# A change to a kernel

A Trainium2 kernel in raw Bass. Each change is traced through the code before it is run; then its result is given, and at the end why.

## The inputs

From the reference program:

~~~python
kernel_name = 'mk_gps_d1_gnn_r8_c3a2b9'
~~~

The reference program's inputs, by name, type and shape:

~~~text
x: float32 [384, 1024]
src: int32 [6144]
dst: int32 [6144]
edge_type_5: int32 [6144]
L0_gnn_edge_type_weights: float32 [4]
L0_gnn_wq: float32 [1024, 1024]
L0_gnn_bq: float32 [1024]
L0_gnn_wk: float32 [1024, 1024]
L0_gnn_bk: float32 [1024]
L0_gnn_wv: float32 [1024, 1024]
L0_gnn_bv: float32 [1024]
L0_gnn_wiq: float32 [1024, 1024]
L0_gnn_biq: float32 [1024]
L0_gnn_wik: float32 [1024, 1024]
L0_gnn_bik: float32 [1024]
L0_gnn_wiv: float32 [1024, 1024]
L0_gnn_biv: float32 [1024]
L0_gnn_wo: float32 [1024, 1024]
L0_gnn_bo: float32 [1024]
L0_mix_Wq: float32 [1024, 1024]
L0_mix_Wk: float32 [1024, 1024]
L0_mix_Wv: float32 [1024, 1024]
L0_mix_Wo: float32 [1024, 1024]
L0_mix_Wf: float32 [256, 64]
L0_ffn_Wr: float32 [1024, 8]
L0_ffn_br: float32 [8]
L0_ffn_W1: float32 [8, 1024, 2048]
L0_ffn_b1: float32 [8, 2048]
L0_ffn_W2: float32 [8, 2048, 1024]
L0_ffn_b2: float32 [8, 1024]
~~~

## The kernel

This version passes the check below. Parts that the changes do not touch are left out, as marked.

~~~python
from contextlib import ExitStack
import concourse.bass as bass
from concourse import mybir
F32 = mybir.dt.float32
F32R = mybir.dt.float32r
BF16 = mybir.dt.bfloat16
I32 = mybir.dt.int32
U32 = mybir.dt.uint32
ALU = mybir.AluOpType
ACT = mybir.ActivationFunctionType
AX = mybir.AxisListType
P = 128
N = 384
NT = N // P
DM = 1024
KT = DM // P
H = 16
HD = DM // H
FD = 256
E = 6144
EB = 3
ET = E // P // EB
NE = 8
DF = 2048
FT = DF // P
SLOTS = P
ROUNDS = -(-N // SLOTS)
PASSES = NE + 1
ALL_PASSES = PASSES + (ROUNDS - 1) * NE
ZERO_BLOCKS = 3
EPS = 1e-5
NEG = -1e30
SCALE = HD ** -0.5
PIECE = KT * P
UNIT = 2 * PIECE
RAW = 4
TURN = 2 * RAW
SPLIT = 4
AHEAD = 3
BANKS = 4
TURNS = 11
C = TURNS * ZERO_BLOCKS * P // NE
LAYER_PIECES = TURNS * TURN
PAIRS = TURN
T_V, V2, T_Q, Q2, T_K, K2, OUT = (PAIRS + 2 * TURN + i * TURN for i in range(7))
WIDE = {k for first, count in ((0, 4), (V2, 4), (OUT, 8)) for k in range(first, first + 2 * count, 2)}
EDGE_FIRST = T_V + 6
UNITS = 16
F_TURNS = UNITS // RAW
F_PIECES = 2 * UNITS
UP = 3
EDGE_STEPS = 26
EDGE_SLOTS = 8 * EB
MASK_STEPS = 14
PRE = 4
def build(nc, x, edges, etw, bias, wall, wf, wr, br, wffn, bffn, yrows, out):
    rows = yrows
    b_dram = nc.dram_tensor("b_dram", (3, NE * 3 * KT, P), BF16, kind="Internal").ap()
    with ExitStack() as ctx:
        def sb(name, shape, dt=F32):
            return ctx.enter_context(nc.sbuf_tensor(name, shape, dt))
        def sem(name):
            return ctx.enter_context(nc.semaphore(name))
        bank = [ctx.enter_context(nc.psum_tensor(f"bank{i}", [P, 512], F32)) for i in range(2 * BANKS)]
        raw = sb("raw", [P, RAW, UNIT])
        whi = sb("whi", [P, SPLIT, PIECE], F32R)
        wlo = sb("wlo", [P, SPLIT, PIECE], F32R)
# ... lines 68 to 70 left out
        dense = sb("dense", [P, 3 * KT, N])
# ... lines 72 to 82 left out
        biases = sb("biases", [P, 7 * KT])
# ... lines 84 to 107 left out
        mo_t = mo[:, :].rearrange("p (t d) -> p t d", t=NT)
        dflat = dense[:, :, :].rearrange("p k n -> p (k n)")
        free_d = dflat[:, 2 * KT * N:3 * KT * N]
        qf = [free_d[:, i * 2 * N:(i + 1) * 2 * N].rearrange("p (f n) -> p f n", f=2) for i in range(2)]
        kf = [free_d[:, (2 + i) * 2 * N:(3 + i) * 2 * N].rearrange("p (t f) -> p t f", t=NT) for i in range(2)]
        prob = [free_d[:, i * NT * N:(i + 1) * NT * N].rearrange("p (t n) -> p t n", t=NT) for i in range(2)]
        ecol = free_d[:, 0:3 * ET]
        ekey = free_d[:, 48:48 + ET]
        eval_ = free_d[:, 64:64 + ET]
        edup = free_d[:, 80:80 + ET]
        epow = free_d[:, 96:96 + ET]
        escale = free_d[:, 112:113]
        ejunk = free_d[:, 128:256]
        kb = free_d[:, 256:768].rearrange("p (b n) -> p b n", b=4)
        node_iota = free_d[:, 768:768 + N]
        hot_s = free_d[:, 1152:1152 + 2 * N].bitcast(BF16).rearrange("p (b n) -> p b n", b=4)
        hot_d = free_d[:, 1920:1920 + 2 * N].bitcast(BF16).rearrange("p (b n) -> p b n", b=4)
        ecol_i = free_d[:, 2688:2688 + EB * 3 * ET].bitcast(I32).rearrange("p (b c) -> p b c", b=EB)
        zero16 = free_d[:, 2832:2832 + N // 2].bitcast(BF16)
        tab, tmp, diag = free_d[:, 0:N], free_d[:, N:2 * N], free_d[:, 2 * N:2 * N + P]
        b_turn = dflat[:, 0:3 * P].bitcast(BF16).rearrange("p (n i c) -> p n i c", n=3, i=2)
        ones32 = dflat[:, 3 * P:4 * P]
        b_part16 = [dflat[:, 4 * P + n * 96:4 * P + (n + 1) * 96].bitcast(BF16) for n in range(3)]
        b_part = [dflat[:, 2 * DM + n * 192:2 * DM + (n + 1) * 192] for n in range(3)]
        b_left = dflat[:, 2 * DM + 576:2 * DM + 768]
        bo_diag = dflat[:, DM:2 * DM].rearrange("p (j n) -> p j n", j=KT)
        v_flat = v_tok[:, :, :, :].rearrange("p t h d -> p (t h d)")
        norm = sb("norm", [P, 2, N])
        qk = [t_all[:, i * 4 * N:(i + 1) * 4 * N].rearrange("p (m a n) -> p m a n", m=2, a=2) for i in range(2)]
# ... lines 137 to 150 left out
        in_edges = sem("in_edges")
# ... lines 152 to 155 left out
        used = sem("used")
        evicted = sem("evicted")
        v_full = sem("v_full")
        v_done = sem("v_done")
        v2_full = sem("v2_full")
        v2_done = sem("v2_done")
        x2_full = sem("x2_full")
        bo_ready = sem("bo_ready")
        bo_full = sem("bo_full")
        bo_added = sem("bo_added")
        biv_ready = sem("biv_ready")
        ones_ready = sem("ones_ready")
        edge_consts = sem("edge_consts")
        kb_ready = sem("kb_ready")
        hot_s_ready = sem("hot_s_ready")
        t_hi_done = sem("t_hi_done")
        dve_seq = sem("dve_seq")
        act_seq = sem("act_seq")
        var_ready = sem("var_ready")
        std_ready = sem("std_ready")
        xn_ready = sem("xn_ready")
        gp_full = sem("gp_full")
        gp_act = sem("gp_act")
        gp_dve = sem("gp_dve")
        hi_copy = sem("hi_copy")
        a_ready = sem("a_ready")
        wf_split = sem("wf_split")
# ... lines 183 to 185 left out
        mo_lo = sem("mo_lo")
        ekey_ready = sem("ekey_ready")
        ekey_turned = sem("ekey_turned")
        edup_done = sem("edup_done")
        hots_ready = sem("hots_ready")
        hots_used = sem("hots_used")
# ... lines 192 to 232 left out
        b_out = sem("b_out")
# ... lines 234 to 259 left out
        def gp_bank(name, i):
            return bank[BANKS + gp[name, i] % BANKS]
        def gp_take(eng, name, i):
            n = gp[name, i] - BANKS
            if n >= 0:
                eng.wait_ge(gp_act if gp_by[n] == "act" else gp_dve, gp_by[:n + 1].count(gp_by[n]))
        def gp_wait(eng, name, i):
            eng.wait_ge(gp_full, gp[name, i] + 1)
# ... lines 268 to 270 left out
        starts = [k for k in range(LAYER_PIECES) if k - 1 not in WIDE]
        def width(k):
            return 2 if k in WIDE else 1
        def ahead(k):
            before = starts[starts.index(k) - 1] if k else 0
            return [n for n in starts if before < n + width(n) - SPLIT <= k]
        def part(k):
            return raw[:, (k // 2) % RAW, (k % 2) * PIECE:(k % 2 + width(k)) * PIECE]
        def ring(m, k):
            return m[:, k % SPLIT:k % SPLIT + width(k), :].rearrange("p a n -> p (a n)")
        def take(eng, n):
# ... lines 282 to 289 left out
            elif n - 4 < KT:
                eng.wait_ge(evicted, n - 4 + 1)
            elif n - 4 < KT + 2 * NT:
                eng.wait_ge(v2_done, n - 4 - KT + 1)
            else:
                eng.wait_ge(evicted, n - 4 - 2 * NT + 1)
        def ring_bank(n):
            return bank[2 + n] if n < 4 else bank[(2 + n) % 4]
        def feature(h, i):
            b = gp_bank("feat", 4 * h + i)
            if i < 2:
                return qf[h % 2][:, i, :], b[:, 0:N]
            if i == 2:
                return kf[h % 2][:, 0:2, :], b[:, :].rearrange("p (t f) -> p t f", t=2)
            return kf[h % 2][:, 2, :], b[:, 0:FD]
        block = ctx.enter_context(nc.Block())
        @block.sync
        def _(sp):
            for t in range(NT):
                sp.dma_start(x_tok[:, t, :], x[t]).then_inc(in_x[t], 16)
            for dst, src in ((biases[:, :], bias), (wr_sb[:, :, :], wr), (br_sb[:, :], br), (etw_sb[:, :], etw),
                             (wf_sb[0:HD, :], wf), (wf_sb[HD:P, :], wf), (bffn_sb[:, :], bffn.rearrange("p e g -> p (e g)"))):
                sp.dma_start(dst, src).then_inc(in_small, 16)
            sp.wait_ge(consts, 1)
            def fetch(n):
                sp.wait_ge(lo_done, 2 * n + 2)
                dst = raw[:, n % RAW, :]
                quarter = dst.rearrange("p (j n) -> p j n", j=4)
                k = 2 * n
                if k < PAIRS or V2 <= k < T_Q:
                    first, m = (8, n) if k < PAIRS else (32, n - V2 // 2)
                    for i in range(2):
                        src = wall[first + m // 2 * 2 + i].rearrange("p (f h n) -> p f h n", f=2, h=2)
                        sp.dma_start(quarter[:, 2 * i:2 * i + 2, :], src[:, :, m % 2, :]).then_inc(raw_in[n % RAW], 16)
                elif k < T_V:
                    c = n - PAIRS // 2
                    for i in range(2):
                        sp.dma_start(dst[:, i * PIECE:(i + 1) * PIECE],
                                     wall[4 * i + c // 2][:, c % 2 * PIECE:(c % 2 + 1) * PIECE]).then_inc(raw_in[n % RAW], 16)
                elif k < OUT:
                    first = 28 if k < V2 else 12 + (k - T_Q) // TURN * 4
                    sp.dma_start(dst, wall[first + n % 4]).then_inc(raw_in[n % RAW], 32)
                else:
                    m = n - OUT // 2
                    src = wall[36 + m // 4 * 4:40 + m // 4 * 4].rearrange("j p (w h n) -> p j w h n", w=2, h=2)
                    sp.dma_start(quarter, src[:, :, m // 2 % 2, m % 2, :]).then_inc(raw_in[n % RAW], 32)
            for n in range(LAYER_PIECES // 2):
                fetch(n)
                if n < TURNS * ZERO_BLOCKS:
                    sp.dma_start(rows[n * P:(n + 1) * P, :].rearrange("p (a n) -> p a n", a=4),
                                 zero[:, :].rearrange("p (a n) -> p a n", a=1).to_broadcast([P, 4, 256])).then_inc(zeroed, 16)
            def unit(g, u, e):
                sp.wait_ge(lo_done, g * F_PIECES + LAYER_PIECES + 2 * u + 2)
                dst = raw[:, u % RAW, :].rearrange("p (j n) -> p j n", j=4)
                if u < 8:
                    for i in range(2):
                        src = wffn[bass.ds(e * UNITS + u // 2 * 2 + i, 1)].rearrange("a p (f h n) -> (a p) f h n", f=2, h=2)
                        sp.dma_start(dst[:, 2 * i:2 * i + 2, :], src[:, :, u % 2, :]).then_inc(raw_in[u % RAW], 16)
                else:
                    src = wffn[bass.ds(e * UNITS + u // 4 * 4, 4)].rearrange("j p (q n) -> p j q n", q=4)
                    sp.dma_start(dst, src[:, :, u % 4, :]).then_inc(raw_in[u % RAW], 32)
            def expert(g, e, e_next):
                for u in range(PRE, UNITS):
                    unit(g, u, e)
                    if u == UNITS // 2:
                        sp.wait_ge(x_turned, 2 * g + 2)
                        sp.dma_start(x_slot, rows[bass.ds((g + 1) * SLOTS, SLOTS), :]).then_inc(x_in, 16)
                for u in range(PRE):
                    unit(g + 1, u, e_next)
            sp.wait_ge(b_out, 32)
            sp.wait_ge(av_done, KT)
            sp.dma_start(b16, b_dram.rearrange("n (e g) p -> (n e) (g p)", e=NE)).then_inc(b_in, 16)
            for u in range(PRE):
                unit(0, u, 0)
            with sp.Fori(0, NE - 1) as g:
                expert(g, g, g + 1)
            sp.wait_ge(routed, 1)
            busiest = sp.value_load(extra[0:1, 0:1], min_val=0, max_val=NE - 1)
            more = sp.value_load(over[0:1, 0:1], min_val=0, max_val=1)
# ... lines 369 to 375 left out
            for t in range(NT):
                sp.wait_ge(fin, t + 1)
                sp.dma_start(out[t], x_tok[:, t, :]).then_inc(stored, 16)
            sp.wait_ge(stored, 16 * NT)
        @block.gpsimd
        def _(pool):
# ... lines 382 to 412 left out
            def expert(g, e):
                pool.wait_ge(biased, g + 1)
                pool.tensor_copy(pick[:, :], picks[:, bass.ds(e, 1)].to_broadcast([P, P])).then_inc(pick_ready, 1)
            for h in range(H + 4):
                if h < H:
                    pool.wait_ge(qf_hi, h + 1)
                    pool.tensor_tensor(qf_s[h % 2][:, 1, :, :], qf[h % 2], qf_s[h % 2][:, 0, :, :].bitcast(F32), ALU.subtract).then_inc(qf_lo, 1)
                if h % 2 == 1 and h >= 5:
                    c = (h - 5) // 2
                    pool.wait_ge(mix_done, 2 * c + 2)
                    pool.wait_ge(norm_inv, 2 * c + 2)
                    pool.tensor_tensor(moT[:, c, :], moT[:, c, :], norm[:, c % 2, :], ALU.mult).then_inc(mix_norm, 1)
                if h == H:
                    pool.wait_ge(qf_lo, H)
                    pool.wait_ge(kv_full, H)
                    pool.iota(node_iota, pattern=[[1, N]], base=0, channel_multiplier=0,
                              allow_small_or_imprecise_dtypes=True).then_inc(edge_consts, 1)
                    pool.memset(zero16, 0.0).then_inc(edge_consts, 1)
                    for i in range(ET):
                        last = pool.memset(epow[:, i:i + 1], 2.0 ** (4 * i - 38))
                    last.then_inc(edge_consts, 1)
                    pool.memset(escale, 2.0 ** -120).then_inc(edge_consts, 1)
                    pool.dma_start(ecol_i, edges).then_inc(in_edges, 16)
            es = ecol[:, 0:ET]
            for m in range(EB):
                for j in range(4):
                    pool.wait_ge(ekey_ready, m + 1)
                    if m + j:
                        pool.wait_ge(ekey_turned, 4 * m + j)
                    for i in range(4):
                        last = pool.tensor_copy(kb[:, i, :], ekey[:, 4 * j + i:4 * j + i + 1].to_broadcast([P, P]))
                    last.then_inc(kb_ready, 1)
                for j in range(4):
                    if m + j:
                        pool.wait_ge(hots_used, 4 * m + j)
                    for i in range(4):
                        c = 4 * j + i
                        last = pool.tensor_scalar(hot_s[:, i, :], node_iota, es[:, c:c + 1], None, ALU.is_equal)
                    last.then_inc(hot_s_ready, 1)
            def split2_lo(c):
                for m in range(2):
                    pool.wait_ge(qk_hi, 2 * KT + 2 * c + m + 1)
                    pool.tensor_tensor(qk2[c % 2][:, m, 1, :], dense[:, m * KT + c, :], qk2[c % 2][:, m, 0, :].bitcast(F32), ALU.subtract)\
                        .then_inc(qk_lo, 1)
            split2_lo(0)
            for h in range(H + 4):
                if h % 2 == 0 and h // 2 + 1 < KT:
                    split2_lo(h // 2 + 1)
                if h % 2 == 1 and h >= 5:
                    c = (h - 5) // 2
                    pool.wait_ge(av_hi, c + 1)
# ... lines 464 to 470 left out
            pool.wait_ge(routed, 1)
            pool.wait_ge(zeroed, 16 * TURNS * ZERO_BLOCKS)
            for c in range(2):
                for t in range(NT):
                    pool.indirect_dma_start(out=rows, out_offset=bass.IndirectOffsetOnAxis(ap=posi[:, c, t:t + 1].bitcast(U32), axis=0),
                                            in_=mo_t[:, t, :], in_offset=None).then_inc(scattered, 16)
            with pool.Fori(0, PASSES) as g:
                expert(g, g)
# ... lines 479 to 489 left out
        def _(act):
            seq = [0]
            def link(ins):
                seq[0] += 1
                ins.then_inc(act_seq, 1)
                act.wait_ge(act_seq, seq[0])
            def hi(k):
                if k % 2 == 0:
                    act.wait_ge(raw_in[(k // 2) % RAW], (k // TURN + 1) * 32)
                act.wait_ge(used, k + width(k))
                act.activation(ring(whi, k), part(k), ACT.Copy).then_inc(hi_done, width(k))
            def v_out(o):
                for t in range(NT):
                    if t < NT - 1:
                        act.wait_ge(v_full, (NT - 1) * o + t + 1)
                    else:
                        act.wait_ge(used, 4 * o + 4 + SPLIT)
                    act.activation(v_tok[:, t, H // 2 * o:H // 2 * (o + 1), 0:HD],
                                   bank[NT * o + t][:, :].rearrange("p (h d) -> p h d", d=HD), ACT.Copy).then_inc(v_done, 1)
            def qk_high(c, m):
                if c >= 2:
                    act.wait_ge(gp_full, gp["feat", 8 * (c - 2) + 7] + 1)
                act.wait_ge(used, PAIRS + 2 * c + m + 1 + SPLIT)
                act.activation(qk[c % 2][:, m, 0, :], bank[2 + m][:, 0:N], ACT.Copy).then_inc(qk_hi, 1)
            def t_high(first, n, j, b):
                act.wait_ge(used, first + j + 1 + SPLIT)
                act.activation(T_hi[:, j, :], ring_bank(n)[:, 0:N], ACT.Identity,
                               bias=biases[:, b * KT + j:b * KT + j + 1]).then_inc(t_hi_done, 1)
            act.wait_ge(var_ready, 1)
            act.activation(small[:, 8:8 + NT], small[:, 4:4 + NT], ACT.Sqrt).then_inc(std_ready, 1)
# ... lines 520 to 538 left out
            for i in range(2):
                w = min(P, NE * 3 * KT - i * P)
                act.dma_start(b_dram[:, i * P:i * P + w, :].rearrange("n r p -> r n p"), b_turn[0:w, :, i, :]).then_inc(b_out, 16)
            hi(6)
            v_out(0)
# ... lines 544 to 551 left out
            def kv_high(g):
                own, other = (slice(HD * (p % 2), HD * (p % 2) + HD) for p in (g, g + 1))
                b = bank[0][:, 0:2 * (HD + 1)].rearrange("p (f d) -> p f d", f=2)
                act.wait_ge(kv_full, g + 1)
                if g >= 2:
                    act.wait_ge(mix_full, g - 1)
                act.activation(kv[g % 2][:, 0, :, own], b[:, :, 0:HD], ACT.Copy)
                act.activation(kv[g % 2][:, 0, :, other], b[:, :, HD:HD + 1].to_broadcast([P, 2, HD]), ACT.Copy).then_inc(kv_hi, 1)
# ... lines 560 to 587 left out
            for k in starts:
# ... lines 589 to 596 left out
                elif k < T_Q:
                    o = (k - V2) // 4
                    if (k - V2) % 4 == 2:
                        for t in range(NT):
# ... lines 601 to 606 left out
                            act.activation(v_tok[:, t, H // 2 * o:H // 2 * (o + 1), 0:HD],
                                           ring_bank(KT + NT * o + t)[:, :].rearrange("p (h d) -> p h d", d=HD), ACT.Copy).then_inc(v2_done, 1)
                elif k < Q2:
                    t_high(T_Q, k - V2 + 2 * NT, k - T_Q, 0)
                elif T_K <= k < K2:
                    t_high(T_K, k - V2 + 2 * NT, k - T_K, 2)
            def split2_hi(c):
                if c >= 2:
                    act.wait_ge(sc_full, NT * (2 * (c - 2) + 2))
                for m in range(2):
                    act.activation(qk2[c % 2][:, m, 0, :], dense[:, m * KT + c, :], ACT.Copy).then_inc(qk_hi, 1)
            act.wait_ge(used, K2 + SPLIT)
            act.wait_ge(evicted, 5 * TURN)
            act.wait_ge(mix_full, H)
            act.wait_ge(mix_norm, KT)
# ... lines 622 to 660 left out
            def hi_f(g, u):
                act.wait_ge(raw_in[u % RAW], g * F_TURNS * 32 + (TURNS * 32 + (u // RAW + 1) * 32))
                act.wait_ge(used, g * F_PIECES + LAYER_PIECES + SPLIT + 2 * (u - UP))
                act.activation(hi_ring[u % RAW], raw[:, u % RAW, :], ACT.Copy).then_inc(hi_done, 2)
            act.wait_ge(used, LAYER_PIECES + SPLIT)
            for u in range(UP):
# ... lines 667 to 670 left out
            for i in range(KT):
                gp_wait(act, "xlT", i)
                act.activation(dense[:, i, :], gp_bank("xlT", i)[:, 0:N], ACT.Copy).then_inc(gp_act, 1)
            act.wait_ge(cent, 1)
            act.activation(rt[:, 1], rt[:, 0], ACT.Exp).then_inc(rexp, 1)
            def x_high(p):
                for j in range(2):
                    act.wait_ge(x_turned, 2 * p + j + 1)
                    act.activation(xt[:, 4 * j:4 * j + 4, 0, :], bank[6 + j][:, :].rearrange("p (k c) -> p k c", k=4), ACT.Copy).then_inc(x_hi, 1)
            def h_copy(g, b):
                act.wait_ge(used, g * F_PIECES + LAYER_PIECES + SPLIT + 4 * b + 4)
                act.activation(h_row[:, b % 2, :], bank[b % 2][:, :], ACT.Copy).then_inc(h_copied, 1)
            def h_high(g, b):
                act.wait_ge(h_turned, 4 * g + b + 1)
                act.activation(hid[:, 4 * b:4 * b + 4, 0, :], bank[4 + b % 2][:, :].rearrange("p (k c) -> p k c", k=4), ACT.Relu).then_inc(h_hi, 1)
            def y_store(g, i):
                act.wait_ge(used, g * F_PIECES + LAYER_PIECES + SPLIT + 24 + 8 * i)
                if i == 0:
                    act.wait_ge(y_in, g * 32 + 32)
                act.activation(y_row[:, i * 512:(i + 1) * 512], bank[2 + i][:, :], ACT.Copy).then_inc(y_copied, 1)
                act.wait_ge(y_copied, 2 * g + i + 3)
                act.dma_start(rows[bass.ds(g * SLOTS, SLOTS), i * 512:(i + 1) * 512], y_row[:, i * 512:(i + 1) * 512]).then_inc(y_in, 16)
            def expert(g):
                for u in range(UNITS):
                    if u in (2, 4, 6, 8):
                        h_copy(g, u // 2 - 1)
                    if u in (3, 5, 7, 9):
                        h_high(g, u // 2 - 1)
                    if u == 12:
                        y_store(g, 0)
                    if u == 14:
                        x_high(g + 1)
                    hi_f(g, u + UP)
                y_store(g, 1)
            act.sem_inc(y_copied, 2)
            act.sem_inc(y_in, 32)
            act.wait_ge(scattered, 16 * 2 * NT)
            act.dma_start(x_slot, rows[0:SLOTS, :]).then_inc(x_in, 16)
            x_high(0)
            with act.Fori(0, PASSES) as g:
# ... lines 711 to 720 left out
        def _(pe):
            def piece(k, dst, rhs_hi, rhs_lo):
                pe.wait_ge(lo_done, k + 1 + TURN)
                w_hi = ring(whi, k).rearrange("p (c o) -> p c o", c=KT)
                w_lo = ring(wlo, k).rearrange("p (c o) -> p c o", c=KT)
                for c in range(KT):
                    pe.matmul(dst, w_hi[:, c, :], rhs_hi[:, c, :], start=(c == 0), stop=False)
                    pe.matmul(dst, w_hi[:, c, :], rhs_lo[:, c, :], start=False, stop=False)
                    last = pe.matmul(dst, w_lo[:, c, :], rhs_hi[:, c, :], start=False, stop=(c == KT - 1))
                last.then_inc(used, 1)
            def wide(k, t, dst, x_hi, x_lo, first, last):
                pe.wait_ge(lo_done, k + 2 + TURN)
                w_hi = ring(whi, k).rearrange("p (j c n) -> p c j n", j=4, c=4)
                w_lo = ring(wlo, k).rearrange("p (j c n) -> p c j n", j=4, c=4)
                out4 = dst[:, :].rearrange("p (j n) -> p j n", j=4)
                tok = slice(t * P, (t + 1) * P)
                for c in range(4):
                    pe.matmul(out4, x_hi[:, c, tok], w_hi[:, c, :, :], start=(first and c == 0), stop=False)
                    pe.matmul(out4, x_hi[:, c, tok], w_lo[:, c, :, :], start=False, stop=False)
                    ins = pe.matmul(out4, x_lo[:, c, tok], w_hi[:, c, :, :], start=False, stop=(last and c == 3))
                return ins
# ... lines 742 to 824 left out
            def edge_slot(s):
                m, j = s // 8, s % 8
                if s == 0:
                    pe.wait_ge(edge_consts, 4)
                    pe.wait_ge(evicted, 4)
                    pe.wait_ge(gp_dve, gp_by[:gp["feat", 4 * H - 1] + 1].count("dve"))
                    for t in range(NT):
                        pe.matmul(bank[BANKS + t][:, 0:N], zero16[:, 0:P], zero16, start=True, stop=True)
                if j < 4:
                    pe.wait_ge(kb_ready, m * 4 + j + 1)
                    if m + j:
                        pe.wait_ge(edup_done, m * EDGE_STEPS + (8 + 4 * j if j else 0))
                    for i in range(4):
                        last = pe.transpose(bank[7][:, i * P:(i + 1) * P], kb[:, i, :], ident[:, :])
                    last.then_inc(ekey_turned, 1)
                else:
                    pe.wait_ge(hot_s_ready, m * 4 + j - 3)
                    pe.wait_ge(hots_ready, m * 4 + j - 3)
                    for i in range(4):
                        for t in range(NT):
                            last = pe.matmul(bank[BANKS + t][:, 0:N], hot_s[:, i, t * P:(t + 1) * P], hot_d[:, i, :],
                                             start=False, stop=True, skip_group_check=True)
                    last.then_inc(hots_used, 1)
            for k in starts:
                if k < PAIRS + 2 + H + 2 or k >= OUT:
                    continue
                if V2 <= k < T_Q:
                    o, kh = (k - V2) // 4, (k - V2) // 2 % 2
                    for t in range(NT):
                        n = KT + NT * o + t
                        if kh == 0:
                            take(pe, n)
                        if k == V2 and t == 0:
                            pe.wait_ge(evicted, KT)
                        ins = wide(k, t, ring_bank(n), T_hi[:, 4 * kh:4 * kh + 4], T_lo[:, 4 * kh:4 * kh + 4], kh == 0, kh == 1)
                        if t < NT - 1 and kh == 1:
                            ins.then_inc(v2_full, 1)
                    ins.then_inc(used, 2)
                else:
                    n = k - T_V if k < V2 else k - V2 + 2 * NT
                    take(pe, n)
                    if k == Q2 or k == K2:
                        pe.wait_ge(evicted, k - V2)
                    piece(k, ring_bank(n)[:, 0:N], *((A_hi, A_lo) if k < V2 or T_Q <= k < Q2 or T_K <= k < K2 else (T_hi, T_lo)))
                for e in range(width(k)):
                    if 0 <= k + e - EDGE_FIRST < EDGE_SLOTS:
                        edge_slot(k + e - EDGE_FIRST)
            pe.wait_ge(mask_read, NT)
            pe.wait_ge(evicted, 5 * TURN)
            pe.wait_ge(v2_done, 2 * NT)
            for h in range(H + 3):
                if h < H:
                    lo = HD * (h % 2)
                    q, kk = (qk2[h // 2 % 2][lo:lo + HD, m] for m in range(2))
                    pe.wait_ge(qk_lo, 2 * KT + 2 * (h // 2) + 2)
                    for t in range(NT):
                        if h >= 1:
                            pe.wait_ge(sc_done, NT * (h - 1) + t + 1)
                        for n, (q_part, k_part) in enumerate(((0, 0), (0, 1), (1, 0))):
                            last = pe.matmul(sc_bank[t][:, 0:N], q[:, q_part, t * P:(t + 1) * P], kk[:, k_part, :],
                                             start=(n == 0), stop=(n == 2))
# ... lines 886 to 939 left out
            def turn_x(p):
                pe.wait_ge(x_in, 16 * p + 16)
                for j in range(2):
                    for k in range(4):
                        last = pe.transpose(bank[6 + j][:, k * P:(k + 1) * P], x_slot[:, (4 * j + k) * P:(4 * j + k + 1) * P], ident[:, :])
                    last.then_inc(x_turned, 1)
            def turn_h(g, b):
                pe.wait_ge(h_copied, 4 * g + b + 1)
                if b >= 2:
                    pe.wait_ge(h_lo, 4 * g + b - 1)
                for k in range(4):
                    last = pe.transpose(bank[4 + b % 2][:, k * P:(k + 1) * P], h_row[:, b % 2, k * P:(k + 1) * P], ident[:, :])
                last.then_inc(h_turned, 1)
            def bias_row(b, col):
                return pe.matmul(bank[b][:, :], pick[0:3 * NE, :], b16[:, col:col + 512], start=True, stop=False)
            def unit(g, u, b, lhs, final):
                pe.wait_ge(lo_done, g * F_PIECES + LAYER_PIECES + TURN + 2 * u + 2)
                w_hi, w_lo = (m[u % RAW].rearrange("p (j c n) -> p c j n", j=4, c=4) for m in (hi_ring, lo_ring))
                for c in range(4):
                    for n, (x_part, w) in enumerate(((0, w_hi), (0, w_lo), (1, w_hi))):
                        last = pe.matmul(bank[b][:, :].rearrange("p (j n) -> p j n", j=4), lhs[:, c, x_part, :], w[:, c, :, :],
                                         start=False, stop=(final and c == 3 and n == 2))
                last.then_inc(used, 2)
# ... lines 963 to 995 left out
        def _(dve):
            seq = [0]
            def link(ins):
                seq[0] += 1
                ins.then_inc(dve_seq, 1)
                dve.wait_ge(dve_seq, seq[0])
            dve.sem_inc(lo_done, TURN)
            def lo(k):
                dve.wait_ge(hi_done, k + width(k))
                dve.tensor_tensor(ring(wlo, k), part(k), ring(whi, k).bitcast(F32), ALU.subtract).then_inc(lo_done, width(k))
            def normalize(n):
                mv = small[:, 12:12 + 2 * NT].rearrange("p (t a) -> p t a", a=2)
# ... lines 1008 to 1016 left out
                link(last)
                dve.tensor_scalar(small[:, 4:4 + NT], mv[:, :, 1], EPS, None, ALU.add).then_inc(var_ready, 1)
                dve.wait_ge(std_ready, n + 1)
                r = small[:, 0:NT]
# ... lines 1021 to 1044 left out
            dve.tensor_tensor(bo_diag, ident[:, :].rearrange("p (a n) -> p a n", a=1).to_broadcast([P, KT, P]),
                              biases[:, 6 * KT:7 * KT].rearrange("p (j a) -> p j a", a=1).to_broadcast([P, KT, P]), ALU.mult).then_inc(bo_ready, 1)
            dve.wait_ge(wf_split, 1)
            dve.tensor_tensor(wf_s[:, 1, :], wf_sb[:, :], wf_s[:, 0, :].bitcast(F32), ALU.subtract).then_inc(wf_split, 1)
# ... lines 1049 to 1053 left out
            for own in range(2):
                for side in range(2):
                    dve.tensor_copy(biv2[HD * side:HD * side + HD, :, own], biases[HD * own:HD * own + HD, 5 * KT:6 * KT]).then_inc(biv_ready, 1)
            lo(4)
            lo(6)
# ... lines 1059 to 1068 left out
            def qk_low(c, m):
                dve.wait_ge(qk_hi, 2 * c + m + 1)
                dve.tensor_tensor(qk[c % 2][:, m, 1, :], bank[2 + m][:, 0:N], qk[c % 2][:, m, 0, :].bitcast(F32), ALU.subtract).then_inc(qk_lo, 1)
            def t_low(n, j, b):
                dve.wait_ge(t_hi_done, j + 1 + (0 if n < KT else KT if n < Q2 - V2 + 2 * NT else 2 * KT))
                dve.scalar_tensor_tensor(out=T_lo[:, j, :], in0=ring_bank(n)[:, 0:N], scalar=biases[:, b * KT + j:b * KT + j + 1],
                                         in1=T_hi[:, j, :].bitcast(F32), op0=ALU.add, op1=ALU.subtract).then_inc(evicted, 1)
            qk_low(0, 0)
            lo(12)
            qk_low(0, 1)
            def invert(c, half):
                dve.wait_ge(norm_ready, 2 * c + 2)
                n = norm[:, c % 2, half * N // 2:(half + 1) * N // 2]
                dve.reciprocal(n, n).then_inc(norm_inv, 1)
            for h in range(H + 2):
# ... lines 1084 to 1086 left out
                if h >= 2:
# ... lines 1088 to 1091 left out
                    if g >= 4:
                        dve.wait_ge(mix_norm, (g - 4) // 2 + 1)
                    dve.tensor_scalar(norm[own, g // 2 % 2, :], o[other, 0:N], 1e-6, None, ALU.add).then_inc(norm_ready, 1)
                    dve.tensor_copy(moT[own, g // 2, :], o[own, 0:N]).then_inc(mix_done, 1)
                if k < T_V:
# ... lines 1097 to 1105 left out
                if h < H:
                    for i in range(4):
                        dst, src = feature(h, i)
                        dve.wait_ge(feat_exp, 4 * h + i + 1)
                        dve.scalar_tensor_tensor(out=dst, in0=src, scalar=0.0, in1=dst, op0=ALU.max, op1=ALU.add).then_inc(gp_dve, 1)
                        if i == 1 or i == 3:
                            dve.wait_ge(gp_dve, gp_by[:gp["feat", 4 * h + i] + 1].count("dve"))
                            dve.sem_inc(feat_done, 2)
                if h >= 3:
                    invert((h - 3) // 2, (h - 3) % 2)
                for j in range(3) if h == H else range(3, 4) if h == H + 1 else ():
                    t_low(j, j, 4)
            invert(KT - 1, 1)
            dve.wait_ge(sp_ln, 1)
            link(dve.tensor_tensor(ln, ln, pos_w, ALU.add))
            link(dve.tensor_scalar(ln, ln, 1.0 / SCALE, None, ALU.mult))
            es, ed, ety = ecol[:, 0:ET], ecol[:, ET:2 * ET], ecol[:, 2 * ET:3 * ET]
            steps = [0]
            def edge_step(ins):
                steps[0] += 1
                ins.then_inc(edup_done, 1)
                dve.wait_ge(edup_done, steps[0])
            def edge_before(m, j):
                if j == 0:
                    if m == 0:
                        dve.wait_ge(edge_consts, 4)
                        dve.wait_ge(in_edges, 16)
                        dve.wait_ge(b_out, 32)
                    else:
                        dve.wait_ge(hots_used, 4 * m)
                    edge_step(dve.tensor_copy(ecol, ecol_i[:, m, :]))
                    edge_step(dve.tensor_scalar(ekey, es, float(N), None, ALU.mult))
                    edge_step(dve.tensor_tensor(ekey, ekey, ed, ALU.add))
                    dve.sem_inc(ekey_ready, 1)
                    edge_step(dve.tensor_scalar(eval_, ety, 0.0, 4.0, ALU.is_equal, ALU.mult))
                    edge_step(dve.tensor_tensor(eval_, eval_, ety, ALU.add))
                    edge_step(dve.tensor_tensor(eval_, eval_, epow, ALU.mult))
                    edge_step(dve.tensor_scalar(escale, escale, 2.0 ** (4 * ET), None, ALU.mult))
                    edge_step(dve.tensor_scalar(eval_, eval_, escale, None, ALU.mult))
                if j >= 4:
                    if m + j > 4:
                        dve.wait_ge(hots_used, m * 4 + j - 4)
                    for i in range(4):
                        c = 4 * (j - 4) + i
                        last = dve.tensor_scalar(hot_d[:, i, :], node_iota, ed[:, c:c + 1], eval_[:, c:c + 1], ALU.is_equal, ALU.mult)
                    last.then_inc(hots_ready, 1)
            def edge_after(m, j):
                if j < 4:
                    dve.wait_ge(ekey_turned, m * 4 + j + 1)
                    for i in range(4):
                        c = 4 * j + i
                        edge_step(dve.scalar_tensor_tensor(out=ejunk, in0=bank[7][:, i * P:(i + 1) * P], scalar=ekey[:, c:c + 1],
                                                           in1=later[:, :], op0=ALU.is_equal, op1=ALU.mult, accum_out=edup[:, c:c + 1]))
                if j == 3:
                    edge_step(dve.tensor_scalar(edup, edup, 0.0, None, ALU.is_equal))
                    edge_step(dve.tensor_tensor(eval_, eval_, edup, ALU.mult))
                    assert steps[0] == (m + 1) * EDGE_STEPS, steps[0]
            def edge_mask(m):
                steps = [0]
                def step(ins):
                    steps[0] += 1
                    ins.then_inc(mask_steps, 1)
                    dve.wait_ge(mask_steps, m * MASK_STEPS + steps[0])
                mask = mask8[:, m, :]
                step(dve.tensor_scalar(tmp.bitcast(I32), mask.bitcast(I32), 22, 7, ALU.logical_shift_right, ALU.bitwise_and))
                step(dve.tensor_copy(tab, tmp.bitcast(I32)))
                own = tab[:, m * P:(m + 1) * P]
                step(dve.tensor_scalar(diag, own, 0.0, 6.0, ALU.is_equal, ALU.mult))
                step(dve.tensor_tensor(diag, diag, ident[:, :], ALU.mult))
                step(dve.tensor_tensor(own, own, diag, ALU.add))
                step(dve.tensor_scalar(mask, tab, 0.0, NEG, ALU.is_equal, ALU.mult))
                for code, w in ((2.0, 0), (4.0, 1), (5.0, 2), (6.0, 3)):
                    step(dve.tensor_scalar(tmp, tab, code, small[:, 44 + w:45 + w], ALU.is_equal, ALU.mult))
                    step(dve.tensor_tensor(mask, mask, tmp, ALU.add))
                assert steps[0] == MASK_STEPS, steps[0]
            for k in starts:
                if k < PAIRS + 2 + H + 2 or k >= OUT:
                    continue
                slots = [k + e - EDGE_FIRST for e in range(width(k)) if 0 <= k + e - EDGE_FIRST < EDGE_SLOTS]
                if slots:
                    edge_before(slots[0] // 8, slots[0] % 8)
                n = k - T_V if k < V2 else k - V2 + 2 * NT
                if k < V2:
                    if k == T_V + 4:
                        dve.wait_ge(mix_full, H)
                    t_low(n, k - T_V, 4)
                elif T_Q <= k < Q2:
                    t_low(n, k - T_Q, 0)
                elif T_K <= k < K2:
                    t_low(n, k - T_K, 2)
                elif k >= T_Q:
                    b, j = (1, k - Q2) if k < T_K else (3, k - K2)
                    dve.wait_ge(used, k + 1 + SPLIT)
                    dve.tensor_scalar(dense[:, (KT if b == 3 else 0) + j, :], ring_bank(n)[:, 0:N],
                                      biases[:, b * KT + j:b * KT + j + 1], None, ALU.add).then_inc(evicted, 1)
                for i in ahead(k):
                    lo(i)
                for e in slots:
                    if e != slots[0]:
                        edge_before(e // 8, e % 8)
                    edge_after(e // 8, e % 8)
                if EDGE_FIRST + EDGE_SLOTS <= k + 1 and k == T_K:
                    dve.wait_ge(hots_used, 4 * EB)
                    for t in range(NT):
                        dve.tensor_copy(mask8[:, t, :], bank[BANKS + t][:, 0:N]).then_inc(mask_read, 1)
                    dve.wait_ge(mask_read, NT)
                if k in (T_K + 2, T_K + 6, K2 + 2):
                    edge_mask((k - T_K) // 4)
            for h in range(H + 4):
                if 1 <= h <= H:
                    g = h - 1
                    s = 64 + 16 * (g % 2)
                    dve.wait_ge(exp_done, NT * g + NT)
                    link(dve.reciprocal(small[:, s + 12:s + 12 + NT], small[:, s + 4:s + 4 + NT]))
                    for t in range(NT):
                        last = dve.tensor_scalar(prob[g % 2][:, t, :], prob[g % 2][:, t, :], small[:, s + 12 + t:s + 13 + t], None, ALU.mult)
                    last.then_inc(prob_ready, 1)
                if h < H:
                    s = 64 + 16 * (h % 2)
                    if h >= 2:
                        dve.wait_ge(pt_full, NT * (h - 2) + NT)
                    for t in range(NT):
                        dve.wait_ge(sc_full, NT * h + t + 1)
                        dve.tensor_tensor_reduce(out=prob[h % 2][:, t, :], in0=sc_bank[t][:, 0:N], in1=mask8[:, t, :],
                                                 scale=SCALE, scalar=-3e38, op0=ALU.add, op1=ALU.max,
                                                 accum_out=small[:, s + 8 + t:s + 9 + t]).then_inc(sc_done, 1)
                    dve.wait_ge(sc_done, NT * h + NT)
                    dve.tensor_scalar(small[:, s:s + NT], small[:, s + 8:s + 8 + NT], -1.0, None, ALU.mult).then_inc(neg_ready, 1)
                if 2 <= h < H + 2:
                    g = h - 2
# ... lines 1236 to 1262 left out
            def lo_f(g, u):
                dve.wait_ge(hi_done, g * F_PIECES + LAYER_PIECES + 2 * u + 2)
                dve.tensor_tensor(lo_ring[u % RAW], raw[:, u % RAW, :], hi_ring[u % RAW].bitcast(F32), ALU.subtract)\
                   .then_inc(lo_done, 2)
# ... lines 1267 to 1287 left out
            link(dve.tensor_tensor(sel1, ide, ti[:, :, 1:2].to_broadcast([P, NT, NE]), ALU.is_equal))
            dve.tensor_tensor(sel16[:, :, :], sel0, sel1, ALU.add).then_inc(sel_ready, 1)
            gp_wait(dve, "rank", 0)
            rk = gp_bank("rank", 0)[:, 0:NT * NE].rearrange("p (t e) -> p t e", t=NT)
# ... lines 1292 to 1297 left out
            link(dve.tensor_copy(small[:, 62:63], busy_i[:, 0:1]))
            dve.tensor_scalar(owner, eid[:, :], small[:, 62:63], None, ALU.is_equal).then_inc(busy_ready, 1)
            dve.wait_ge(busy_ready, 1)
            link(dve.tensor_tensor(top, owner, picks[:, 0:NE], ALU.mult))
# ... lines 1302 to 1325 left out
            def x_low(p):
                for j in range(2):
                    dve.wait_ge(x_hi, 2 * p + j + 1)
                    dve.tensor_tensor(xt[:, 4 * j:4 * j + 4, 1, :], bank[6 + j][:, :].rearrange("p (k c) -> p k c", k=4),
                                      xt[:, 4 * j:4 * j + 4, 0, :].bitcast(F32), ALU.subtract).then_inc(x_lo, 1)
            def h_low(g, b):
                dve.wait_ge(h_hi, 4 * g + b + 1)
                dve.scalar_tensor_tensor(out=hid[:, 4 * b:4 * b + 4, 1, :], in0=bank[4 + b % 2][:, :].rearrange("p (k c) -> p k c", k=4), scalar=0.0,
                                         in1=hid[:, 4 * b:4 * b + 4, 0, :].bitcast(F32), op0=ALU.max, op1=ALU.subtract).then_inc(h_lo, 1)
            def expert(g):
                for u in range(UNITS):
                    if u in (3, 5, 7, 9):
                        h_low(g, u // 2 - 1)
                    if u == 14:
                        x_low(g + 1)
                    lo_f(g, u + UP)
# ... lines 1342 to 1356 left out
def kernel(**inputs):
# ... lines 1358 to 1361 left out
    def pieces(w):
        return w.reshape(KT, P, KT, P).transpose(0, 3, 2, 1).reshape(KT, P, PIECE)
    def units(p):
        return p.reshape(-1, 2, P, PIECE).transpose(0, 2, 1, 3).reshape(-1, P, UNIT)
    def columns(v):
        return v.reshape(-1, P).T
    g = {k[7:]: v for k, v in a.items() if k.startswith("L0_gnn_")}
    first = [a["L0_mix_Wq"], a["L0_mix_Wk"], a["L0_mix_Wv"], g["wq"], g["wiq"], g["wk"], g["wik"], g["wv"], g["wiv"]]
    last = np.stack([pieces(g["wo"]), pieces(a["L0_mix_Wo"])], axis=1).reshape(2 * KT, P, PIECE)
# ... lines 1371 to 1389 left out
    aps = {k[3:]: nc.dram_tensor(k, v.shape, mybir.dt.from_np(v.dtype), kind="ExternalInput").ap() for k, v in arrays.items()}
    yrows = nc.dram_tensor("yrows", (NE * C, DM), F32, kind="Internal").ap()
    out = nc.dram_tensor("out", (NT, P, DM), F32, kind="ExternalOutput").ap()
# ... lines 1393 to 1396 left out
~~~

## The check

Each version is built for the chip and then run in the instruction-level simulator with its race detector on. The run must end, and the outputs must be finite and agree with the reference within bounds. A version can fail by a data race, a semaphore race, a deadlock, NaN or inf, wrong values, a read of memory that it has not written, or a refusal by the build. The simulator fills memory that was never written with NaN and refuses most reads of bytes that still belong to an earlier tile.

## Change 1, to the kernel above

~~~diff
--- before.py
+++ after.py
@@ -44,13 +44,13 @@
 PAIRS = TURN
 T_V, V2, T_Q, Q2, T_K, K2, OUT = (PAIRS + 2 * TURN + i * TURN for i in range(7))
 WIDE = {k for first, count in ((0, 4), (V2, 4), (OUT, 8)) for k in range(first, first + 2 * count, 2)}
-EDGE_FIRST = T_V + 6
+EDGE_AT = [T_V + 6, T_V + 7, *range(V2, T_Q, 2), *range(T_Q, T_K + 2)]
+EDGE_SLOT = {k: s for s, k in enumerate(EDGE_AT)}
 UNITS = 16
 F_TURNS = UNITS // RAW
 F_PIECES = 2 * UNITS
 UP = 3
 EDGE_STEPS = 26
-EDGE_SLOTS = 8 * EB
 MASK_STEPS = 14
 PRE = 4
 def build(nc, x, edges, etw, bias, wall, wf, wr, br, wffn, bffn, yrows, out):
@@ -120,8 +120,8 @@
         ejunk = free_d[:, 128:256]
         kb = free_d[:, 256:768].rearrange("p (b n) -> p b n", b=4)
         node_iota = free_d[:, 768:768 + N]
-        hot_s = free_d[:, 1152:1152 + 2 * N].bitcast(BF16).rearrange("p (b n) -> p b n", b=4)
-        hot_d = free_d[:, 1920:1920 + 2 * N].bitcast(BF16).rearrange("p (b n) -> p b n", b=4)
+        hot_s, hot_d = ([m[:, i:i + 2 * N].bitcast(BF16).rearrange("p (b n) -> p b n", b=4) for m, i in ((free_d, f), (dflat, KT * N + f))]
+                        for f in (1152, 1920))
         ecol_i = free_d[:, 2688:2688 + EB * 3 * ET].bitcast(I32).rearrange("p (b c) -> p b c", b=EB)
         zero16 = free_d[:, 2832:2832 + N // 2].bitcast(BF16)
         tab, tmp, diag = free_d[:, 0:N], free_d[:, N:2 * N], free_d[:, 2 * N:2 * N + P]
@@ -167,7 +167,6 @@
         ones_ready = sem("ones_ready")
         edge_consts = sem("edge_consts")
         kb_ready = sem("kb_ready")
-        hot_s_ready = sem("hot_s_ready")
         t_hi_done = sem("t_hi_done")
         dve_seq = sem("dve_seq")
         act_seq = sem("act_seq")
@@ -335,8 +334,9 @@
                     sp.dma_start(quarter, src[:, :, m // 2 % 2, m % 2, :]).then_inc(raw_in[n % RAW], 32)
             for n in range(LAYER_PIECES // 2):
                 fetch(n)
-                if n < TURNS * ZERO_BLOCKS:
-                    sp.dma_start(rows[n * P:(n + 1) * P, :].rearrange("p (a n) -> p a n", a=4),
+                z = n - RAW
+                if 0 <= z < TURNS * ZERO_BLOCKS:
+                    sp.dma_start(rows[z * P:(z + 1) * P, :].rearrange("p (a n) -> p a n", a=4),
                                  zero[:, :].rearrange("p (a n) -> p a n", a=1).to_broadcast([P, 4, 256])).then_inc(zeroed, 16)
             def unit(g, u, e):
                 sp.wait_ge(lo_done, g * F_PIECES + LAYER_PIECES + 2 * u + 2)
@@ -433,7 +433,6 @@
                     last.then_inc(edge_consts, 1)
                     pool.memset(escale, 2.0 ** -120).then_inc(edge_consts, 1)
                     pool.dma_start(ecol_i, edges).then_inc(in_edges, 16)
-            es = ecol[:, 0:ET]
             for m in range(EB):
                 for j in range(4):
                     pool.wait_ge(ekey_ready, m + 1)
@@ -442,13 +441,6 @@
                     for i in range(4):
                         last = pool.tensor_copy(kb[:, i, :], ekey[:, 4 * j + i:4 * j + i + 1].to_broadcast([P, P]))
                     last.then_inc(kb_ready, 1)
-                for j in range(4):
-                    if m + j:
-                        pool.wait_ge(hots_used, 4 * m + j)
-                    for i in range(4):
-                        c = 4 * j + i
-                        last = pool.tensor_scalar(hot_s[:, i, :], node_iota, es[:, c:c + 1], None, ALU.is_equal)
-                    last.then_inc(hot_s_ready, 1)
             def split2_lo(c):
                 for m in range(2):
                     pool.wait_ge(qk_hi, 2 * KT + 2 * c + m + 1)
@@ -838,11 +830,10 @@
                         last = pe.transpose(bank[7][:, i * P:(i + 1) * P], kb[:, i, :], ident[:, :])
                     last.then_inc(ekey_turned, 1)
                 else:
-                    pe.wait_ge(hot_s_ready, m * 4 + j - 3)
                     pe.wait_ge(hots_ready, m * 4 + j - 3)
                     for i in range(4):
                         for t in range(NT):
-                            last = pe.matmul(bank[BANKS + t][:, 0:N], hot_s[:, i, t * P:(t + 1) * P], hot_d[:, i, :],
+                            last = pe.matmul(bank[BANKS + t][:, 0:N], hot_s[j % 2][:, i, t * P:(t + 1) * P], hot_d[j % 2][:, i, :],
                                              start=False, stop=True, skip_group_check=True)
                     last.then_inc(hots_used, 1)
             for k in starts:
@@ -866,9 +857,8 @@
                     if k == Q2 or k == K2:
                         pe.wait_ge(evicted, k - V2)
                     piece(k, ring_bank(n)[:, 0:N], *((A_hi, A_lo) if k < V2 or T_Q <= k < Q2 or T_K <= k < K2 else (T_hi, T_lo)))
-                for e in range(width(k)):
-                    if 0 <= k + e - EDGE_FIRST < EDGE_SLOTS:
-                        edge_slot(k + e - EDGE_FIRST)
+                if k in EDGE_SLOT:
+                    edge_slot(EDGE_SLOT[k])
             pe.wait_ge(mask_read, NT)
             pe.wait_ge(evicted, 5 * TURN)
             pe.wait_ge(v2_done, 2 * NT)
@@ -1125,30 +1115,30 @@
                 steps[0] += 1
                 ins.then_inc(edup_done, 1)
                 dve.wait_ge(edup_done, steps[0])
-            def edge_before(m, j):
-                if j == 0:
-                    if m == 0:
-                        dve.wait_ge(edge_consts, 4)
-                        dve.wait_ge(in_edges, 16)
-                        dve.wait_ge(b_out, 32)
-                    else:
-                        dve.wait_ge(hots_used, 4 * m)
-                    edge_step(dve.tensor_copy(ecol, ecol_i[:, m, :]))
-                    edge_step(dve.tensor_scalar(ekey, es, float(N), None, ALU.mult))
-                    edge_step(dve.tensor_tensor(ekey, ekey, ed, ALU.add))
-                    dve.sem_inc(ekey_ready, 1)
-                    edge_step(dve.tensor_scalar(eval_, ety, 0.0, 4.0, ALU.is_equal, ALU.mult))
-                    edge_step(dve.tensor_tensor(eval_, eval_, ety, ALU.add))
-                    edge_step(dve.tensor_tensor(eval_, eval_, epow, ALU.mult))
-                    edge_step(dve.tensor_scalar(escale, escale, 2.0 ** (4 * ET), None, ALU.mult))
-                    edge_step(dve.tensor_scalar(eval_, eval_, escale, None, ALU.mult))
-                if j >= 4:
-                    if m + j > 4:
-                        dve.wait_ge(hots_used, m * 4 + j - 4)
-                    for i in range(4):
-                        c = 4 * (j - 4) + i
-                        last = dve.tensor_scalar(hot_d[:, i, :], node_iota, ed[:, c:c + 1], eval_[:, c:c + 1], ALU.is_equal, ALU.mult)
-                    last.then_inc(hots_ready, 1)
+            def edge_keys(m):
+                if m == 0:
+                    dve.wait_ge(edge_consts, 4)
+                    dve.wait_ge(in_edges, 16)
+                    dve.wait_ge(b_out, 32)
+                else:
+                    dve.wait_ge(hots_ready, 4 * m)
+                edge_step(dve.tensor_copy(ecol, ecol_i[:, m, :]))
+                edge_step(dve.tensor_scalar(ekey, es, float(N), None, ALU.mult))
+                edge_step(dve.tensor_tensor(ekey, ekey, ed, ALU.add))
+                dve.sem_inc(ekey_ready, 1)
+                edge_step(dve.tensor_scalar(eval_, ety, 0.0, 4.0, ALU.is_equal, ALU.mult))
+                edge_step(dve.tensor_tensor(eval_, eval_, ety, ALU.add))
+                edge_step(dve.tensor_tensor(eval_, eval_, epow, ALU.mult))
+                edge_step(dve.tensor_scalar(escale, escale, 2.0 ** (4 * ET), None, ALU.mult))
+                edge_step(dve.tensor_scalar(eval_, eval_, escale, None, ALU.mult))
+            def edge_hots(m, q):
+                if 4 * m + q >= 2:
+                    dve.wait_ge(hots_used, 4 * m + q - 1)
+                for i in range(4):
+                    c = 4 * q + i
+                    dve.tensor_scalar(hot_s[q % 2][:, i, :], node_iota, es[:, c:c + 1], None, ALU.is_equal)
+                    last = dve.tensor_scalar(hot_d[q % 2][:, i, :], node_iota, ed[:, c:c + 1], eval_[:, c:c + 1], ALU.is_equal, ALU.mult)
+                last.then_inc(hots_ready, 1)
             def edge_after(m, j):
                 if j < 4:
                     dve.wait_ge(ekey_turned, m * 4 + j + 1)
@@ -1160,6 +1150,9 @@
                     edge_step(dve.tensor_scalar(edup, edup, 0.0, None, ALU.is_equal))
                     edge_step(dve.tensor_tensor(eval_, eval_, edup, ALU.mult))
                     assert steps[0] == (m + 1) * EDGE_STEPS, steps[0]
+                    edge_hots(m, 0)
+                if j == 7 and m + 1 < EB:
+                    edge_keys(m + 1)
             def edge_mask(m):
                 steps = [0]
                 def step(ins):
@@ -1181,9 +1174,13 @@
             for k in starts:
                 if k < PAIRS + 2 + H + 2 or k >= OUT:
                     continue
-                slots = [k + e - EDGE_FIRST for e in range(width(k)) if 0 <= k + e - EDGE_FIRST < EDGE_SLOTS]
-                if slots:
-                    edge_before(slots[0] // 8, slots[0] % 8)
+                for i in ahead(k):
+                    lo(i)
+                m, j = divmod(EDGE_SLOT.get(k, -1), 8)
+                if k == EDGE_AT[0] - 1:
+                    edge_keys(0)
+                if m >= 0 and 4 <= j < 7:
+                    edge_hots(m, j - 3)
                 n = k - T_V if k < V2 else k - V2 + 2 * NT
                 if k < V2:
                     if k == T_V + 4:
@@ -1194,23 +1191,19 @@
                 elif T_K <= k < K2:
                     t_low(n, k - T_K, 2)
                 elif k >= T_Q:
-                    b, j = (1, k - Q2) if k < T_K else (3, k - K2)
+                    first, b = (Q2, 1) if k < T_K else (K2, 3)
                     dve.wait_ge(used, k + 1 + SPLIT)
-                    dve.tensor_scalar(dense[:, (KT if b == 3 else 0) + j, :], ring_bank(n)[:, 0:N],
-                                      biases[:, b * KT + j:b * KT + j + 1], None, ALU.add).then_inc(evicted, 1)
-                for i in ahead(k):
-                    lo(i)
-                for e in slots:
-                    if e != slots[0]:
-                        edge_before(e // 8, e % 8)
-                    edge_after(e // 8, e % 8)
-                if EDGE_FIRST + EDGE_SLOTS <= k + 1 and k == T_K:
+                    dve.tensor_scalar(dense[:, b // 2 * KT + k - first, :], ring_bank(n)[:, 0:N],
+                                      biases[:, b * KT + k - first:b * KT + k - first + 1], None, ALU.add).then_inc(evicted, 1)
+                if m >= 0:
+                    edge_after(m, j)
+                if k == EDGE_AT[-1] + 1:
                     dve.wait_ge(hots_used, 4 * EB)
                     for t in range(NT):
                         dve.tensor_copy(mask8[:, t, :], bank[BANKS + t][:, 0:N]).then_inc(mask_read, 1)
                     dve.wait_ge(mask_read, NT)
-                if k in (T_K + 2, T_K + 6, K2 + 2):
-                    edge_mask((k - T_K) // 4)
+                if k in (T_K + 3, T_K + 6, T_K + 9):
+                    edge_mask((k - T_K) // 3 - 1)
             for h in range(H + 4):
                 if 1 <= h <= H:
                     g = h - 1
~~~

### Trace

1. Hunks in order.
   - Constants: `EDGE_AT`/`EDGE_SLOT` replace `EDGE_FIRST`/`EDGE_SLOTS`.
   - Views: `hot_s`, `hot_d` become pairs, one half in `free_d`, one in `dflat[KT*N+f]`.
   - Semaphore `hot_s_ready` is removed.
   - SP: the zeroing DMAs into `rows` shift by `RAW` fetches.
   - Pool: the `hot_s` loop is removed, with its `hots_used` waits.
   - PE: the wait on `hot_s_ready` goes; operands are indexed by `j % 2`; one slot per listed `k`.
   - DVE: `edge_before` splits into `edge_keys` and `edge_hots`; `lo(ahead)` moves to the top of the iteration; the `dense` index is rewritten; mask read and `edge_mask` move.

2. Constants. ET = 16, T_V, V2, T_Q, Q2, T_K, K2, OUT = 24, 32, 40, 48, 56, 64, 72. `EDGE_AT` is 30, 31, then 32, 34, 36, 38, then 40..57: 2 + 4 + 18 = 24 slots = 8·EB. All are members of `starts` (33, 35, 37, 39 are skipped there and in the list). Slots: 30→0, 34→3, 36→4, 38→5, 40→6, 41→7, 42→8, 57→23. A missing key gives divmod(-1, 8) = (-1, 7), so `m >= 0` is false. PE and DVE use the same table.

3. Zeroing. n runs 0..43, z = n − 4, so z covers 0..32 at n = 4..36. That is 33 DMAs, and `zeroed` reaches 528 = 16·11·3, the value Pool waits for before scattering. `fetch(36)` is still inside the loop. No count changes.

4. New memory. `hot_s[1]` is `dflat[4224:4992]` and `hot_d[1]` is `dflat[4992:5760]`; each is 768 fp32 words = 1536 BF16 = 4·384. These are `dense` rows 11 to 14. Who else touches them? The printed early views end at `b_left`, 2·1024 + 768 = 2816; `free_d` starts at 6144. Q2 writes rows 0..7 at k = 48..55. K2 writes row 8 + k − 64, hence row 11 first at k = 67. DVE waits `hots_used` 12 at k = 58, so every PE read is over before that. The first write is at k = 36, after DVE waited `mix_full` H at k = 28. Some view definitions are left out; the printed lines show no overlap.

5. `free_d` halves. `hot_s[0]` at 1152..1920 is now written by DVE, at k = 34. It aliases `qf[1]` and `kf[0]`. DVE waited `edge_consts` 4 in `edge_keys(0)`, and Pool gives those increments after `qf_lo` H and `kv_full` H. The `node_iota` read is covered by that same wait.

6. Double-buffer protocol. PE at slot (m, j) reads buffer j % 2 with q = j − 4, so the parity equals q % 2. Global use u = 4m + q. DVE waits `hots_used` ≥ u − 1 for u ≥ 2, meaning use u − 2 is finished, which is the last one in that buffer. u = 0 and 1 need none. u = 4 (m=1, q=0) waits 3: uses 0..2 done. u = 11 waits 10. Correct throughout.
   Producer side: PE waits `hots_ready` 4m + j − 3 = u + 1. `edge_hots` increments once, on the last of eight in-order DVE instructions, so `hot_s` is covered as well as `hot_d`; the removed semaphore is not missed.

7. Can this deadlock? For j = 4 the producer is `edge_after(m, 3)`, one slot earlier. For j = 5, 6, 7 it is `edge_hots(m, j − 4)`, issued in the iteration of j − 1. At j = 5 DVE calls `edge_hots(m, 2)`, waiting 4m + 1: PE's j = 4 slot at an earlier k, whose `hots_ready` was already given. At m = 1, j = 3 (k = 45), the wait is for 3, met by PE at k = 40. No cycle.

8. `edge_keys`. It runs at k = 29 for m = 0, and in `edge_after(m−1, 7)` for m = 1, 2 (k = 41, 49). The overwrite of `ecol` and `eval_` waits `hots_ready` 4m: at k = 41 that is 4, given by `edge_hots(0, 3)` at k = 40. `ekey` was read by Pool for `kb`; `kb_ready` led to `ekey_turned` 4m, which DVE waited for in `edge_after(m−1, 3)`. Pool no longer reads `ecol`, so its removed `hots_used` waits protected only the removed writes. Steps per m: 8 + 16 + 2 = 26, and the assertion precedes the next keys. `escale` is still multiplied once per m.

9. Edge transposes. PE at j ≥ 1 waits `edup_done` 26m + 8 + 4j, exactly the total after `edge_after(m, j−1)`. At j = 0, m = 1 it waits 26, reached at k = 34. So bank 7 is not written while DVE reads it. Slot 0 at k = 30 gets `kb_ready` from keys made at k = 29, and that `kb` copy also waits on Pool. `edge_keys(0)` needs Pool's constants, which depend on the finished feature phase and not on k = 29.

10. `lo` moved ahead of eviction. At k = 28, `ahead` gives 31; `hi(31)` needs `used` 32, pieces through 27. In general `lo` at k needs PE through piece k − 1. The ACT loop is partly left out. Even if ACT performs `t_high(k)` before that `hi`, it needs only PE's piece k. Piece k needs `lo_done` for k, given three pieces earlier; eviction of n − 4; and the edge slot at the preceding `k`, whose inputs step 7 and step 9 place in an earlier or that same iteration. At k = 48 PE also wants `evicted` 16, met at k = 47. At k = 34, `lo(36)` needs wide piece 32 used; that needs `evicted` 8, given at k = 31. No new cycle.

11. `dense` index: b = 1 gives 0 + k − 48, b = 3 gives 8 + k − 64; both match the old expression, as do the bias columns.

12. Mask. PE's last slot is at k = 57; DVE reads banks 4..6 at k = 58 after `hots_used` 12. Pieces there use banks 0..3, and PE takes other banks only after `mask_read`. `edge_mask` at 59, 62, 65 gives 0, 1, 2, with `mask_steps` continuing 0, 14, 28. `tab`, `tmp`, `diag` cover `free_d[0:896]`, over keys, `kb` and part of `node_iota`, all finished by 57. The last mask is ready before the score loop.

13. Legality. The moved `hot_s` operation is a DVE `tensor_scalar` with an fp32 [P,1] scalar and BF16 SBUF output, like `hot_d`. `es` is defined in the DVE block. The generator unpacks into two lists.

14. Weighing: no fault is found. The riskiest new access is the write of `hot_s[1]`/`hot_d[1]` into `dense` rows 11..14. It is closed against later use by `dve.wait_ge(hots_used, 4 * EB)`, and against PE reuse by `dve.wait_ge(hots_used, 4 * m + q - 1)`. Left-out aliases are the remaining doubt. The forecast is a pass.

Verdict before the run: it passes the check (chance of passing: 86 in 100).

### Result

The version passed the check.

## Why change 1 passed

A near version failed with a data race:

~~~text
RaceCondition: Single-core race (core 0)
WRITE(dense) without proper synchronization with prior op READ(dense) which is DVE instruction #298, but this WRITE is only synchronized with DVE instructions through #295.
Prior Instruction I-7652 : DVE TensorScalarPtr wait:S[hots_used]>=2 out=[dt.bfloat16@dense_set+8448:[[18432, 128], [1, 384]]] in=[dt.float32@dense_set+6912:[[9216, 128], [1, 384]], dt.float32@dense_set+6156:[[9216, 128], [1, 1]]] op0=AluOpType.is_equal reverse0=False op1=AluOpType.bypass reverse1=False apply_transpose=False is_tensor_scalar_addr=False is_scalar_tensor_tensor=False is_tensor_tensor_scan=False negate_second_output=False 
[cut]
~~~

From that version to this one:

~~~diff
--- before.py
+++ after.py
@@ -1121,4 +1121,6 @@
                     dve.wait_ge(in_edges, 16)
                     dve.wait_ge(b_out, 32)
+                else:
+                    dve.wait_ge(hots_ready, 4 * m)
                 edge_step(dve.tensor_copy(ecol, ecol_i[:, m, :]))
                 edge_step(dve.tensor_scalar(ekey, es, float(N), None, ALU.mult))
~~~

The easiest place to break is reuse of `ecol`. `edge_keys(1)` runs at k = 41, one iteration after the `edge_hots(0, 3)` that DVE issues at k = 40. That call reads `es[:, c:c + 1]`, `ed` and `eval_`. The next keys overwrite them, starting with `dve.tensor_copy(ecol, ecol_i[:, m, :])`. Both sides are on DVE, but the checker's message shows that queue order alone does not count as synchronization. `dve.wait_ge(hots_ready, 4 * m)` waits for 4, and the fourth increment sits on the last instruction of `edge_hots(0, 3)`.

The near version lacks exactly that `else` branch. Its message names a DVE read waiting `hots_used`>=2, which is 4·0 + 3 − 1. Its scalar is at 6156 = 6144 + 12, so it is column 12 of `es`, the first column of q = 3. Its output at BF16 element 8448 is word 4224, which is `hot_s[1]`. The later WRITE is not printed in full; it is likely the `ecol` copy of `edge_keys(1)`, synchronized only through DVE #295 while the read is #298.

The old kernel waited `dve.wait_ge(hots_used, 4 * m)`. The new wait is weaker but enough, since PE reads none of `ecol`, `ekey` or `eval_`, and the hot buffers that it does read have their own `hots_used` waits.

On a chip. No chip run of this version is shown, and a pass in the simulator leaves that open.

The trace in hindsight. The forecast was right. Step 8 decided it: it places the wait for 4 at k = 41 and its last increment in `edge_hots(0, 3)` at k = 40, which is the pair in the near version's message. Step 14 ranks another access as riskiest, but step 8 had closed this one.

Step 10 is false in "given three pieces earlier": `lo(36)` and `lo(40)` are issued at k = 34 and k = 38, two earlier, as step 10's own k = 34 case shows. The conclusion stands.

Steps 4 and 10 rest partly on left-out lines (view definitions and the ACT loop). The pass settles both doubts for the simulator only.

To carry over. When a producer gets double buffers and its consumer wait is relaxed, check separately that the producer's own source columns are not overwritten before its last read has completed. In this check that needs a wait or an explicit drain even between two DVE instructions of the same queue: as the near version's message shows, queue order alone does not count.
